# A change to a kernel

A Trainium2 kernel in raw Bass. Each change is traced through the code before it is run; then its result is given, and at the end why.

## The inputs

From the reference program:

~~~python
kernel_name = 'mk_prb_d2_jaxref_r8_79e052'
~~~

The reference program's inputs, by name, type and shape:

~~~text
L0_attn_x: float32 [2, 1024, 256]
L0_attn_A_log: float32 [256, 16]
L0_attn_D_param: float32 [256]
L0_attn_x_proj_w: float32 [160, 256]
L0_attn_dt_proj_w: float32 [256, 128]
L0_attn_dt_proj_b: float32 [256]
L0_ffn_router_w: float32 [8, 256]
L0_ffn_gate_w: float32 [8, 176, 256]
L0_ffn_up_w: float32 [8, 176, 256]
L0_ffn_down_w: float32 [8, 256, 176]
L1_attn_wq_sem: float32 [256, 1024]
L1_attn_wk_sem: float32 [256, 1024]
L1_attn_wq_geo: float32 [256, 1024]
L1_attn_wk_geo: float32 [256, 1024]
L1_attn_wv: float32 [256, 2048]
L1_attn_wo: float32 [2048, 256]
L1_attn_gate_logit: float32 [16]
L1_ffn_gate_w: float32 [60, 256]
L1_ffn_shared_gate_w: float32 [1, 256]
L1_ffn_w13: float32 [60, 352, 256]
L1_ffn_w2: float32 [60, 256, 176]
L1_ffn_se_gate_up_w: float32 [1408, 256]
L1_ffn_se_down_w: float32 [256, 704]
~~~

## The kernel

This version passes the check below. Parts that the changes do not touch are left out, as marked.

~~~python
from contextlib import ExitStack
import numpy as np
import concourse.bass as bass
from concourse import mybir
F32 = mybir.dt.float32
F32R = mybir.dt.float32r
BF16 = mybir.dt.bfloat16
I32 = mybir.dt.int32
U32 = mybir.dt.uint32
ALU = mybir.AluOpType
ACT = mybir.ActivationFunctionType
AX = mybir.AxisListType
P = 128
BATCH, SEQ, D = 2, 1024, 256
T = BATCH * SEQ
NT = T // P
DC = D // P
NG = 4
GT = NT // NG
EPS = 1e-5
STATES, RANK = 16, 128
E0, E1 = 8, 60
# ... lines 23 to 36 left out
HEADS, QK = 16, 64
class Route:
    def __init__(self, tiles_n, slots, result, etab_dram, w13_dram, w2_dram, routed, n_weights):
        self.tiles_n, self.routed, self.n_weights = tiles_n, routed, n_weights
# ... lines 41 to 50 left out
def build(nc, x_in, a_log, d_param, xproj, dtproj, dt_bias, w13_0, w2_0,
          router1, w13_1, w2_1, shared13, shared2, wqk, wv_pairs, wo_h, gate_logit, rope, out):
    ctx = ExitStack()
    with ctx:
        def sb(name, shape, dt=F32):
            return ctx.enter_context(nc.sbuf_tensor(name, shape, dt))
        def sem(name):
            return ctx.enter_context(nc.semaphore(name))
        def dram(name, shape, dt=F32):
            return nc.dram_tensor(name, shape, dt).ap()
        ps = ctx.enter_context(nc.psum_tensor("ps", [P, 8, 512], F32))
# ... lines 62 to 71 left out
        ident_b = sb("ident_b", [P, P], BF16)
        before = sb("before", [P, P], BF16)
        ones_b = sb("ones_b", [P, P], BF16)
        zero_b = sb("zero_b", [P, P], BF16)
# ... lines 76 to 83 left out
        def sb0(name, shape, dt=F32):
            return base0.enter_context(nc.sbuf_tensor(name, shape, dt))
# ... lines 86 to 183 left out
        def sbk(name, shape, dt=F32):
            return ctx1.enter_context(nc.sbuf_tensor(name, shape, dt))
        ctx1 = ExitStack()
        xnr = sbk("xnr", [P, DC, T], F32R)
        xnl = sbk("xnl", [P, DC, T], F32R)
        gsc = sbk("gsc", [P, 2, HEADS])
# ... lines 190 to 200 left out
        def sba(name, shape, dt=F32):
            return att.enter_context(nc.sbuf_tensor(name, shape, dt))
# ... lines 203 to 208 left out
        xnT1 = until_heads.enter_context(nc.sbuf_tensor("xnT1", [P, DC, T], F32))
        until_heads.close()
        qkr = sba("qkr", [P, 2, 2, SEQ], F32R)
        qkl = sba("qkl", [P, 2, 2, SEQ], F32R)
        wraw = sba("wraw", [P, 2, DC, P])
        wr = sba("wr", [P, 2, 2, DC, P], F32R)
        wl = sba("wl", [P, 2, 2, DC, P], F32R)
        wvraw = sba("wvraw", [P, DC, 2 * P])
        wvr = sba("wvr", [P, DC, 2 * P], F32R)
        wvl = sba("wvl", [P, DC, 2 * P], F32R)
        woraw = sba("woraw", [P, D])
        wor = sba("wor", [P, 2, D], F32R)
        wol = sba("wol", [P, 2, D], F32R)
        rope_t = sba("rope_t", [P, 2, SEQ])
        otr = sba("otr", [P, 2 * P], F32R)
        otl = sba("otl", [P, 2 * P], F32R)
        sw = sba("sw", [P, 2, 512])
# ... lines 226 to 232 stand in the diff
        pb = sbo("pb", [P, 2, SEQ])
        v = sbo("v", [P, 8, 2 * P])
        pt = [sbo("pt0", [P, 6, 2 * P]), sbo("pt1", [P, 8, 2 * P])]
        R1 = Route(TILES1, sorted1, result1, etab1, w13_1, w2_1, TILES1, E1)
        route_buffers(R1, 1, E1, K1, lambda n, sh, dt=F32: route_early[n] if n in route_early else sbo(n, sh, dt), E1 + 1,
                            lambda n, sh, dt=F32: kept[n], E1 + 1)
# ... lines 239 to 245 left out
        def sbm(name, shape, dt=F32):
            return over3.enter_context(nc.sbuf_tensor(name, shape, dt))
        ring_buffers(R1, 1, lambda n, sh, dt=F32: early[n] if n in early else sbm(n, sh, dt))
# ... lines 249 to 259 left out
        s_x = [sem(f"x_loaded{g}") for g in range(NG)]
# ... lines 261 to 265 left out
        s_xn = sem("xn_ready")
# ... lines 267 to 294 left out
        s_mask = sem("mask_made")
        s_par1 = sem("params1_loaded")
        s_gate = sem("gate_step")
        s_gact = sem("gate_exp")
        s_xnT1_ps = sem("xn1T_in_psum")
        s_xnT1 = sem("xn1T_copied")
        s_split = sem("xn1_split")
        s_wraw = sem("head_weights_loaded")
        s_wsc = sem("head_weights_scaled")
        s_ws = sem("head_weights_split")
        s_wor = sem("wo_loaded")
        s_wos = sem("wo_split")
        s_rnd = sem("weights_rounded")
        s_wvraw = sem("value_weights_loaded")
        s_wvr = sem("value_weights_rounded")
        s_wvs = sem("value_weights_split")
# ... lines 311 to 316 stand in the diff
        s_b6 = sem("bank6_filled")
        s_otr = sem("output_rounded")
        s_e6 = sem("bank6_taken")
        s_b7 = sem("bank7_filled")
        s_a7 = sem("bank7_swapped")
        s_e7 = sem("bank7_taken")
        s_t2 = sem("rotated")
        s_cols = sem("slot_columns_copied")
        s_staged = sem("token_tile_staged")
        s_rot = sem("rotation_added")
# ... lines 327 to 330 left out
        s_w1 = sem("weights1_step")
        s_w1a = sem("weights1_exp")
        s_xnr = sem("xn1_rounded")
# ... lines 334 to 339 stand in the diff
        s_shs = sem("shared_weights_split")
        s_shgu = sem("shared_gate_up_ready")
        s_sht = sem("shared_tanh_ready")
# ... lines 343 to 348 left out
        def w(eng, s, value):
            if not isinstance(value, int) or value > 0:
                eng.wait_ge(s, value)
# ... lines 352 to 358 left out
        def route_dve(v, r):
            n = [0]
            def step(ins):
                n[0] += 1
                ins.then_inc(r.step, 1)
                v.wait_ge(r.step, n[0])
# ... lines 365 to 385 left out
            v.tensor_tensor(r.cumx[:], r.cum[:], r.m[:], ALU.subtract).then_inc(r.m_ready, 1)
# ... lines 387 to 393 left out
            half = r.E // 2
# ... lines 395 to 407 left out
        def route_pe(pe, r):
            pe.wait_ge(r.m_ready, 1)
            half = r.E // 2
# ... lines 411 to 593 left out
        def shared_splits(g):
            def first():
                g.wait_ge(s_shw, 32)
            def piece(m):
                if m < 2 * DC * 2:
                    sl = (slice(None), m // 4, slice((m % 4) * 352, (m % 4 + 1) * 352))
                    split_piece(g, m, sh_raw13[sl], sh13[0][sl], sh13[1][sl])
                else:
                    sl = (slice(None), slice((m % 2) * 3, (m % 2) * 3 + 3))
# ... lines 603 to 614 left out
        def shared_down(pe, n):
# ... lines 616 to 619 left out
            for tile in range(4):
                bank, cols = total_bank(block, tile)
# ... lines 622 to 647 left out
        def shared_dve(v):
# ... lines 649 to 660 left out
            def add_block(block):
                v.wait_ge(s_shdn, SHC * (block + 1))
                w(v, R1.added, done[0])
                for tile in range(4):
                    i = 4 * block + tile
                    bank, cols = total_bank(block, tile)
# ... lines 667 to 669 left out
            for n in range(UNITS):
# ... lines 671 to 673 left out
                v.scalar_tensor_tensor(sh_ga[0:rows, n % 2], sh_th[0:rows, n % 2], 1.0, ps[0:rows, gate, :], ALU.add, ALU.mult).then_inc(s_shg, 1)
                v.wait_ge(s_shg, n + 1)
                w(v, s_shhr, n - 1)
                v.scalar_tensor_tensor(sh_h[0:rows, n % 2], sh_ga[0:rows, n % 2], 0.5, ps[0:rows, up, :], ALU.mult, ALU.mult).then_inc(s_shh, 1)
# ... lines 678 to 681 left out
                v.tensor_tensor(sh_hl[0:rows, n % 3], sh_h[0:rows, n % 2], sh_hr[0:rows, n % 3].bitcast(F32), ALU.subtract).then_inc(s_shhl, 1)
# ... lines 683 to 702 left out
        def piece_fill(pair, hh, p):
            return second_fill(pair, p) if hh else first_fill(pair, (Q0, K0, Q1, K1_)[p])
# ... lines 705 to 718 left out
        def first_heads(hp):
            return isinstance(hp, int) and hp == 0
        def last_pair(hp):
            return isinstance(hp, int) and hp == PAIRS_H - 1
        def three(pe, out_ap, a_r, a_l, b_r, b_l, start, stop):
# ... lines 724 to 729 stand in the diff
                if qt == 4:
                    w(pe, s_ql, 4 * it + 4)
                if qt == 8:
                    w(pe, s_ql, 4 * it + 6)
                qn = qt % 8
                bank = 2 * (qt % 2)
                for c in range(0, qn + 1, 4):
                    cols = min(4, qn + 1 - c) * P
# ... lines 738 to 759 stand in the diff
                    t0 = b * SEQ + (2 * m + a) * P
                    o = ps[:, 7, a * 2 * P:(a + 1) * 2 * P]
                    for c in range(DC):
                        last = three(pe, o, xnr[:, c, t0:t0 + P], xnl[:, c, t0:t0 + P], wvr[:, c], wvl[:, c], c == 0, c == DC - 1)
                last.then_inc(s_b7, 1)
# ... lines 765 to 779 left out
            def project_out(it, g, slot):
                pe.wait_ge(s_e6, project_fill(it, g) - 1)
                for a in range(2):
# ... lines 783 to 800 stand in the diff
                next_b = ((c + 1) % 4) // 2
                for qt in range(8):
                    transposes(it, qt)
                    if qt < 6:
                        scores(it, qt + 2, hh)
                    elif not last:
                        scores(it, qt + 2, 1 - hh)
                    if qt % 2 == 0:
                        p, g = qt // 2, qt // 2 - 1
                        if not last:
                            if p == 0 and next_b == 0:
                                pe.wait_ge(s_ws, 2 * hp + c // 3 * 2 + (1 - hh) + 1)
# ... lines 813 to 815 left out
                        elif not first(it):
                            if hh == 1:
                                pe.wait_ge(s_e7, value_fill(pair, 3))
                            output(it - 1, 3, 1 - hh)
                    else:
                        g = qt // 2 - 1
                        if g >= 0:
                            if g == 0 and b == 0:
                                pe.wait_ge(s_wos, 2 * hp + hh + 1)
                            project_out(it, g, hh)
                        elif not first(it):
                            project_out(it - 1, 3, 1 - hh)
                        if hh == 0:
                            m = qt // 2
                            if m == 0 and b == 0:
                                pe.wait_ge(s_wvs, hp + 1)
                            values(m, b, value_fill(pair, m))
# ... lines 833 to 838 stand in the diff
                    act.wait_ge(s_T, CHUNKS * it + ci + 1)
                    g = qt // 2
                    if qt % 2 == 0 and j0 == 0:
                        w(act, s_b6, output_fill(it, g - 2) if g >= 2 else output_fill(it - 1, g + 2))
                    cols = slice((qt % 2) * P, (qt % 2 + 1) * P)
                    act.copy(pt[g % 2][:, j0:j1, cols], ps[:, 4 + ci % 2, 0:(j1 - j0) * P].rearrange("p (j q) -> p j q", q=P)).then_inc(s_pl, 1)
            def exp_tile(it, qt, par):
# ... lines 846 to 850 left out
                qn, par = qt % 8, par if qt < 8 else 1 - par
                cols = (qn + 1) * P
# ... lines 853 to 863 stand in the diff
            def output(it, g):
                act.wait_ge(s_b6, output_fill(it, g))
                act.copy(otr[:], ps[:, 6, 0:2 * P]).then_inc(s_otr, 1)
            def softmax_sums(i):
# ... lines 868 to 880 stand in the diff
            exp_tile(0, 0, 0)
            exp_tile(0, 1, 0)
            def body(hp, c, last):
                it, pair, hh = 4 * hp + c, 2 * hp + c // 2, c % 2
                n0 = 4 * (it + 1)
# ... lines 886 to 890 left out
                for qt in range(8):
                    probs(it, qt)
                    if qt % 2 == 0:
                        p = qt // 2
                        if qt > 0 and not last:
                            rounded(n0 + p - 1, p - 1, 1 - hh)
                        elif qt == 0 and not first(it):
                            rounded(4 * it + 3, 3, hh)
# ... lines 899 to 905 stand in the diff
                            exp_tile(it, qt + 2, hh)
                        if qt != 2:
                            take_output(qt)
                    elif qt < 6 or not last:
# ... lines 910 to 926 stand in the diff
                step(last)
# ... lines 928 to 933 stand in the diff
            step(v.tensor_copy(idx_b[:], r.idx[:, :, 0:K1].rearrange("p i k -> p k i")))
            for k in range(K1):
# ... lines 936 to 941 stand in the diff
            step(v.tensor_tensor_scan(r.cum[:].rearrange("p e i -> p (e i)"), r.keep[:].rearrange("p e i -> p (e i)"),
                                      r.m[:].rearrange("p e i -> p (e i)"), 0.0, ALU.mult, ALU.add))
            v.tensor_tensor(r.cumx[:], r.cum[:], r.m[:], ALU.subtract).then_inc(r.m_ready, 1)
            return done
        def route1_ranks(v, done):
            r = R1
            def step(ins):
                done[0] += 1
                ins.then_inc(r.step, 1)
                v.wait_ge(r.step, done[0])
# ... lines 952 to 958 left out
            half = E1 // 2
# ... lines 960 to 967 left out
            def step(ins):
                done[0] += 1
                ins.then_inc(r.step, 1)
                v.wait_ge(r.step, done[0])
            step(v.tensor_tensor(r.prod[:], r.rank[:], r.hot[:, k], ALU.mult))
            step(v.tensor_reduce(r.slotf[:, k, :], r.prod[:].rearrange("p e i -> p i e"), AX.X, ALU.add))
        def route1_table(v, done):
            r = R1
            def step(ins):
                done[0] += 1
                ins.then_inc(r.step, 1)
                v.wait_ge(r.step, done[0])
            v.tensor_copy(r.slot[:], r.slotf[:]).then_inc(r.slots_ready, 1)
# ... lines 981 to 984 left out
        def weights1(v):
            v.wait_ge(s_w1a, NT + 2)
            v.tensor_scalar(R1.weight[:, :, K1], R1.weight[:, :, K1], 1.0, None, ALU.add).then_inc(s_w1, 1)
            v.wait_ge(s_w1, 1)
            v.reciprocal(R1.weight[:, :, K1:6], R1.weight[:, :, K1:6]).then_inc(s_w1, 1)
# ... lines 990 to 1001 stand in the diff
                dve.wait_ge(s_qr, n + 1)
                o = (slice(None), buf, p % 2, slice((p // 2) * 512, (p // 2 + 1) * 512))
                dve.tensor_tensor(qkl[o], t1[:, p % 2, :], qkr[o].bitcast(F32), ALU.subtract).then_inc(s_ql, 1)
            def turned(n, p, bank=7):
                dve.wait_ge(s_a7, n + 1)
                w(dve, s_ql, n - 1)
                dve.tensor_tensor(t1[:, p % 2, :], ps[:, bank, :], rope_t[:, 0, (p // 2) * 512:(p // 2 + 1) * 512], ALU.mult).then_inc(s_e7, 1)
            def values(m, fill):
                dve.wait_ge(s_b7, fill)
                dve.tensor_copy(v[:, 2 * m:2 * m + 2, :].rearrange("p i d -> p (i d)"), ps[:, 7, :]).then_inc(s_e7, 1)
            def output(it, g):
                dve.wait_ge(s_otr, 4 * it + g + 1)
                dve.tensor_tensor(otl[:], ps[:, 6, 0:2 * P], otr[:].bitcast(F32), ALU.subtract).then_inc(s_e6, 1)
            def add_out(it, g, b_out, par):
                dve.wait_ge(s_b6, project_fill(it, g))
                for a in range(2):
                    qn = 2 * g + a
                    i = b_out * 8 + qn
                    last = dve.scalar_tensor_tensor(xr[:, i, :], ps[:, 6, a * D:(a + 1) * D], rinv[:, par, qn:qn + 1], xr[:, i, :], ALU.mult, ALU.add)
                last.then_inc(s_e6, 1)
            def invert(it, g, par):
# ... lines 1023 to 1065 stand in the diff
                prev_b = ((c + 3) % 4) // 2
                n0 = 4 * (it + 1)
                for qt in range(8):
                    if qt < 6 or not last:
                        max_tile(it, qt + 2, hh)
# ... lines 1071 to 1082 left out
                    else:
# ... lines 1084 to 1089 left out
                        if hh == 0:
                            values(qt // 2, value_fill(pair, qt // 2))
                    if first_heads(hp) and c < 2 and qt in (3, 7):
                        route1_slots(dve, routed, 2 * c + qt // 4)
                    if first_heads(hp) and c == 1 and qt == 7:
                        route1_table(dve, routed)
                    if first_heads(hp) and c == 2 and qt == 1:
# ... lines 1097 to 1115 stand in the diff
        def att_pool(g):
            def rotate(it, p, fill):
                n = 4 * it + p
                g.wait_ge(s_a7, n + 1)
                g.tensor_tensor(sw[64:128, p % 2, :], sw[64:128, p % 2, :], rope_t[64:128, 1, (p // 2) * 512:(p // 2 + 1) * 512], ALU.mult).then_inc(s_t2, 1)
                g.wait_ge(s_t2, n + 1)
                g.wait_ge(s_e7, fill)
                g.tensor_tensor(t1[64:128, p % 2, :], t1[64:128, p % 2, :], sw[64:128, p % 2, :], ALU.add).then_inc(s_rot, 1)
            g.wait_ge(s_par1, 64)
# ... lines 1125 to 1130 stand in the diff
                    g.tensor_copy(staged[:], xn[:, bass.ds(tile, 1), :].rearrange("p o d -> p (o d)")).then_inc(s_staged, 1)
                    g.wait_ge(s_staged, tile + 1)
                g.wait_ge(s_cols, 3 * before + 2)
                g.tensor_tensor(fence[:], iota_p[:], iota_p[:], ALU.add).then_inc(s_cols, 1)
# ... lines 1135 to 1141 stand in the diff
                g.wait_ge(s_rot, 4 * it + 4)
                if not first_heads(hp):
                    scatter(2 * hp + c // 2, c % 2, it)
                elif c >= 2:
# ... lines 1146 to 1155 stand in the diff
            def load_qk(h):
                w(sp, s_ws, h)
                sp.dma_start(wraw[:], wqk[bass.ds(h, 1)].rearrange("o p a c n -> (o p) a c n")).then_inc(s_wraw, 16)
            def load_values(hp):
                w(sp, s_wvs, hp)
                sp.dma_start(wvraw[:], wv_pairs[bass.ds(hp, 1)].rearrange("o p c n -> (o p) c n")).then_inc(s_wvraw, 16)
            def load_wo(h):
                w(sp, s_wos, h)
                sp.dma_start(woraw[:], wo_h[bass.ds(h, 1)].rearrange("o p n -> (o p) n")).then_inc(s_wor, 16)
# ... lines 1165 to 1177 left out
        def _(sp):
            for g in range(NG):
                sp.dma_start(xr[:, g * GT:(g + 1) * GT, :],
                             x_in[g * GT * P:(g + 1) * GT * P, :].rearrange("(i p) d -> p i d", p=P)).then_inc(s_x[g], 16)
            sp.wait_ge(s_const, 1)
            zero_fill(sp, R0)
            sp.wait_ge(s_bcc, NG)
# ... lines 1185 to 1187 left out
            def c_row(b, j):
                for q in range(2):
                    it = 2 * j + q
                    w(sp, s_hc, 2 * it - 2)
                    sp.dma_start(crow[:, q, :], c_rows[bass.ds(it - b * STATES, 1), b * SEQ:(b + 1) * SEQ]
                                 .to_broadcast([P, SEQ])).then_inc(s_crow[q], 16)
# ... lines 1194 to 1196 left out
            sp.wait_ge(R0.scattered, 16 * NT)
            experts_sp(sp, R0)
            sp.wait_ge(s_yT_ps, NT // 2)
            sp.dma_start(rw1[:], router1).then_inc(s_par1, 16)
            sp.dma_start(rope_t[:], rope).then_inc(s_par1, 16)
            sp.dma_start(gsc[:, 0, :], gate_logit.to_broadcast([P, HEADS])).then_inc(s_par1, 16)
            sp.dma_start(gsc[:, 1, :], gate_logit.to_broadcast([P, HEADS])).then_inc(s_par1, 16)
# ... lines 1204 to 1214 left out
            for q in range(NG):
                sp.wait_ge(R1.shared_added, (q + 1) * GT)
                sp.wait_ge(R1.added, (q + 1) * GT * K1)
                sp.dma_start(out[q * GT * P:(q + 1) * GT * P, :].rearrange("(i p) d -> p i d", p=P),
                             xr[:, q * GT:(q + 1) * GT, :]).then_inc(s_out, 16)
            sp.wait_ge(s_out, 16 * NG)
            for q in range(RING):
                sp.wait_ge(R1.stored[q], 16 * R1.routed // RING + R1.stored_before)
# ... lines 1223 to 1225 left out
        def _(g):
            n = [0]
            def step(ins):
                n[0] += 1
                ins.then_inc(s_const, 1)
                g.wait_ge(s_const, n[0])
# ... lines 1232 to 1245 left out
            for q in range(NG):
                g.wait_ge(s_var, q + 1)
                g.tensor_tensor(stat[:, 1, q * GT:(q + 1) * GT], stat[:, 0, q * GT:(q + 1) * GT],
                                neg_half[:, q * GT:(q + 1) * GT], ALU.pow).then_inc(s_rstd, 1)
            route_pool(g, R0)
            def weigh(b, j):
                for q in range(2):
                    it = 2 * j + q
                    g.wait_ge(s_crow[q], 16 * (j + 1))
                    for c in range(DC):
                        g.wait_ge(s_scan, 2 * it + c + 1)
                        w(g, s_ysum, 2 * it + c - 3)
                        g.tensor_tensor(hc[:, q, c], state[:, q, c], crow[:, q], ALU.mult).then_inc(s_hc, 1)
            state_pairs(g, weigh)
            g.wait_ge(R0.scattered, 16 * NT)
            experts_pool(g, R0)
            gather_pool(g, R0, range(GT))
            for q in range(NG):
                if q < NG - 1:
                    gather_pool(g, R0, range((q + 1) * GT, (q + 2) * GT))
# ... lines 1266 to 1278 stand in the diff
            gather_pool(g, R1, range(NT))
        N_CONST = 10
        @block.vector
        def _(v):
            def ln(layer):
                def statistics(q):
                    sl = slice(q * GT, (q + 1) * GT)
                    n = 2 * (layer * NG + q)
                    if layer == 0:
                        v.wait_ge(s_x[q], 16)
                    else:
                        gather_dve(v, R0, range(q * GT, (q + 1) * GT))
                        v.wait_ge(R0.added, GT * (q + 1))
                    for i in range(q * GT, (q + 1) * GT):
                        last = v.bn_stats(bn[:, i, :], xr[:, i, :])
                    last.then_inc(s_ln, 1)
                    v.wait_ge(s_ln, n + 1)
                    for i in range(q * GT, (q + 1) * GT):
                        last = v.bn_aggr(mean_var[:, i, :], bn[:, i, :])
                    last.then_inc(s_ln, 1)
                    v.wait_ge(s_ln, n + 2)
                    v.tensor_scalar(stat[:, 0, sl], mean_var[:, sl, 1], EPS, None, ALU.add).then_inc(s_var, 1)
                def normalise(q):
                    v.wait_ge(s_rstd, layer * NG + q + 1)
                    for i in range(q * GT, (q + 1) * GT):
                        last = v.tensor_scalar(xn[:, i, :], xr[:, i, :], mean_var[:, i, 0:1], stat[:, 1, i:i + 1], ALU.subtract, ALU.mult)
                    last.then_inc(s_xn, 1)
                for q in range(NG):
# ... lines 1307 to 1312 stand in the diff
            for q in range(NG):
                v.wait_ge(s_xb, q + 1)
                v.tensor_copy(bcT[:, q * 512:(q + 1) * 512], ps[0:BCR, 6 + q % 2, :]).then_inc(s_bcc, 1)
# ... lines 1316 to 1322 left out
            v.tensor_tensor(R0.weight[:, :, 0], R0.top[:, :, 1], R0.top[:, :, 0], ALU.subtract).then_inc(s_w0, 1)
            for p in range(BATCH * DC):
# ... lines 1325 to 1327 left out
                for k in range(4):
                    v.wait_ge(s_spa, 5 * p + 2 + k)
                    w(v, s_sp, 4 * p + k)
                    v.scalar_tensor_tensor(quads[k], quads[k], FLOORS[k], quads[k - 1] if k else ex, ALU.add, ALU.mult).then_inc(s_sp, 1)
                v.wait_ge(s_sp, 4 * p + 4)
                v.scalar_tensor_tensor(delta[:, c, cols], quads[3], LEAD, pos, ALU.mult, ALU.add).then_inc(s_delta, 1)
                if c == DC - 1:
                    for n in range(b * (TB // 2), (b + 1) * (TB // 2)):
                        v.wait_ge(s_dlT, n + 1)
                        v.tensor_tensor(dxT[:, 2 * n:2 * n + 2, :], ps[:, 6 + n % 2, :].rearrange("p (a d) -> p a d", a=2),
                                        xn[:, 2 * n:2 * n + 2, :], ALU.mult).then_inc(s_dxT, 1)
            v.wait_ge(s_w0, 2)
            v.tensor_scalar(R0.weight[:, :, 0], R0.weight[:, :, 1], 1.0, None, ALU.add).then_inc(s_w0, 1)
# ... lines 1341 to 1343 left out
            def scan(it, q, c):
# ... lines 1345 to 1347 left out
                v.tensor_tensor_scan(state[:, q, c], decay[:, q, c],
                                     ps[:, 4 + 2 * c:6 + 2 * c, :].rearrange("p a t -> p (a t)"), 0.0,
                                     ALU.mult, ALU.add).then_inc(s_scan, 1)
            def last_block(b, it, q):
                w(v, s_dbx, 2 * it - 2)
                v.tensor_scalar(dbxT[:, q, TB - 1, :], dxT[:, b * TB + TB - 1, :], b_col[:, b * TB + TB - 1, bass.ds(it - b * STATES, 1)],
                                None, ALU.mult).then_inc(s_dbxL, 1)
# ... lines 1355 to 1363 left out
            def take_sums(b):
                for c in range(DC):
                    v.wait_ge(s_ysum, 2 * (b + 1) * STATES + c - 1)
                    v.scalar_tensor_tensor(delta[:, c, b * SEQ:(b + 1) * SEQ], xnT[:, c, b * SEQ:(b + 1) * SEQ],
                                           dpar[:, c:c + 1], ps[:, 2 * c:2 * c + 2, :].rearrange("p a t -> p (a t)"),
                                           ALU.mult, ALU.add).then_inc(s_yT, 1)
# ... lines 1370 to 1380 left out
            for i in range(NT // 2):
                v.wait_ge(s_yT_ps, i + 1)
                v.tensor_tensor(xr[:, 2 * i:2 * i + 2, :], xr[:, 2 * i:2 * i + 2, :],
                                ps[:, i % 2, :].rearrange("p (a d) -> p a d", a=2), ALU.add).then_inc(s_yadd, 1)
# ... lines 1385 to 1391 stand in the diff
                ins.then_inc(s_gate, 1)
                v.wait_ge(s_gate, gs[0])
            v.wait_ge(s_gact, 1)
            gstep(v.tensor_scalar(gsc[:], gsc[:], 1.0, None, ALU.add))
# ... lines 1396 to 1401 stand in the diff
            experts_dve(v, R1)
            shared_dve(v)
        @block.scalar
        def _(act):
# ... lines 1406 to 1411 left out
            act.activation(alog[:], alog[:], ACT.Exp).then_inc(s_aneg, 1)
            act.wait_ge(s_aneg, 1)
            act.mul(aneg[:], alog[:], -1.0).then_inc(s_aneg, 1)
            for q in range(NG + 1):
# ... lines 1416 to 1420 left out
                if q:
                    act.wait_ge(s_xd, q)
                    act.copy(dtT[:, (q - 1) * 512:q * 512], ps[:, 4 + (q - 1) % 2, :]).then_inc(s_xdc, 1)
            act.wait_ge(s_const, N_CONST + 4)
            for p in range(BATCH * DC):
# ... lines 1426 to 1433 left out
                act.activation(ex, ex, ACT.Exp, scale=-1.0).then_inc(s_spa, 1)
# ... lines 1435 to 1439 left out
            act.activation(R0.weight[:, :, 1], R0.weight[:, :, 0], ACT.Exp).then_inc(s_w0, 1)
            act.wait_ge(s_aneg, 2)
            act.wait_ge(s_col, 1)
            def terms(b, j):
                for q in range(2):
# ... lines 1445 to 1454 left out
                    for c in range(DC):
                        w(act, s_scan, 2 * it + c - 3)
                        act.activation(decay[:, q, c], delta[:, c, b * SEQ:(b + 1) * SEQ], ACT.Exp,
# ... lines 1458 to 1465 stand in the diff
                        last = act.copy(xnT1[:, c, q * 512:(q + 1) * 512], ps[:, (q % 2) * 2 + c, :])
                    last.then_inc(s_xnT1, 1)
                    for c in range(DC):
                        last = act.copy(xnr[:, c, q * 512:(q + 1) * 512], ps[:, (q % 2) * 2 + c, :])
# ... lines 1470 to 1479 stand in the diff
        @block.tensor
        def _(pe):
            pe.wait_ge(s_const, N_CONST)
            for q in range(NG + 1):
                if q < NG:
                    pe.wait_ge(s_xn, q + 1)
# ... lines 1486 to 1515 left out
            pe.wait_ge(s_xdc, NG)
            for p in range(2):
                dt_piece(p)
            pe.wait_ge(s_bcc, NG)
# ... lines 1520 to 1587 left out
            for q in range(NG + 1):
                if q < NG:
                    pe.wait_ge(s_xn, NG + q + 1)
                    if q >= 2:
                        pe.wait_ge(s_xnr, q - 1)
                    for c in range(DC):
                        for i in range(GT):
                            last = pe.transpose(ps[:, (q % 2) * 2 + c, i * P:(i + 1) * P], xn[:, q * GT + i, c * P:(c + 1) * P], ident[:])
                    last.then_inc(s_xnT1_ps, 1)
                if q:
# ... lines 1598 to 1608 stand in the diff
                shared_gate_up(pe, 0)
            experts_pe(pe, R1, first_shared)
            shared_pe(pe)
def layouts(v):
# ... lines 1613 to 1624 left out
    q = np.concatenate([heads(v['L1_attn_wq_sem'], QK), heads(v['L1_attn_wq_geo'], QK)], axis=3)
    k = np.concatenate([heads(v['L1_attn_wk_sem'], QK), heads(v['L1_attn_wk_geo'], QK)], axis=3)
    wv = v['L1_attn_wv'].reshape(DC, P, HEADS // 2, 2 * P).transpose(2, 1, 0, 3)
    half = QK // 2
# ... lines 1629 to 1655 left out
~~~

## The check

Each version is built for the chip and then run in the instruction-level simulator with its race detector on. The run must end, and the outputs must be finite and agree with the reference within bounds. A version can fail by a data race, a semaphore race, a deadlock, NaN or inf, wrong values, a read of memory that it has not written, or a refusal by the build. The simulator fills memory that was never written with NaN and refuses most reads of bytes that still belong to an earlier tile. The race detector takes semaphore waits and drains, with what follows from them, as order. Queue order serves between TensorE's matmuls and transposes, except in the row-tile case below; on another engine it does not order a compute instruction's write after an earlier compute instruction's read, whatever the distance. It also counts as data races, when nothing orders them, two engines on one PSUM bank and 32-partition quadrant, reads included; two matmuls from different row tiles of one tiling mode into one bank and quadrant; and two Pool instructions in which different Q7 cores both read or both write the same 16 partitions, the cores being counted from each operand's start partition. A wait on an engine's compute instruction covers its earlier compute instructions. Most reads of SBUF or PSUM bytes last written under another tensor's name are refused, padding included.

## Change 1, to the kernel above

~~~diff
--- before.py
+++ after.py
@@ -226,7 +226,7 @@
         slot_cols = sba("slot_cols", [P, 2], U32)
         staged = sba("staged", [P, D])
         fence = sba("fence", [P, 1])
-        maskb = sba("maskb", [P, P], BF16)
+        mask = sba("mask", [P, P])
         over = ExitStack()
         def sbo(name, shape, dt=F32):
             return over.enter_context(nc.sbuf_tensor(name, shape, dt))
@@ -311,6 +311,7 @@
         s_wor2 = sem("wo_rounded")
         s_S = sem("scores_ready")
         s_max = sem("max_ready")
+        s_masked = sem("scores_masked")
         s_exp = sem("exp_ready")
         s_T = sem("probs_transposed")
         s_pl = sem("probs_copied")
@@ -334,6 +335,7 @@
         s_logit = sem("logits1_copied")
         s_top = sem("top_differences_ready")
         s_rank = sem("ranks1_taken")
+        s_kept = sem("scan_mask_made")
         R1.shared_added = sem('shared_added')
         s_shw = sem("shared_weights_loaded")
         s_shr = sem("shared_weights_rounded")
@@ -724,6 +726,13 @@
             pe.matmul(out_ap, a_r, b_r, start=start, stop=False)
             pe.matmul(out_ap, a_l, b_r, start=False, stop=False)
             return pe.matmul(out_ap, a_r, b_l, start=False, stop=stop)
+        FIRST_BANK = (6, 7, 0, 1)
+        def query_key(pe, p, target_b, slot, bank):
+            which, half = p % 2, p // 2
+            sl = slice(target_b * SEQ + half * 512, target_b * SEQ + half * 512 + 512)
+            for c in range(DC):
+                last = three(pe, ps[:, bank, :], wr[:, slot, which, c], wl[:, slot, which, c], xnr[:, c, sl], xnl[:, c, sl], c == 0, c == DC - 1)
+            last.then_inc(s_b7, 1)
         def att_pe(pe):
             def scores(it, qt, buf):
                 w(pe, s_exp, 8 * it + qt - 1)
@@ -738,22 +747,11 @@
                     o = ps[:, bank + c // 4, 0:cols]
                     qs = slice(qn * P, (qn + 1) * P)
                     ks = slice(c * P, c * P + cols)
-                    last = three(pe, o, qkr[:, buf, 0, qs], qkl[:, buf, 0, qs], qkr[:, buf, 1, ks], qkl[:, buf, 1, ks],
-                                 True, qn // 4 != c // 4)
-                    if qn // 4 == c // 4:
-                        last = pe.matmul(ps[:, bank + c // 4, (qn - c) * P:(qn - c + 1) * P], ident_b[:], maskb[:], start=False, stop=True)
+                    last = three(pe, o, qkr[:, buf, 0, qs], qkl[:, buf, 0, qs], qkr[:, buf, 1, ks], qkl[:, buf, 1, ks], True, True)
                 last.then_inc(s_S, 1)
             def piece(p, target_b, slot, fill):
                 w(pe, s_e7, fill - 1)
-                query_key(p, target_b, slot, 7)
-            def query_key(p, target_b, slot, bank):
-                which, half = p % 2, p // 2
-                sl = slice(target_b * SEQ + half * 512, target_b * SEQ + half * 512 + 512)
-                for c in range(DC):
-                    last = three(pe, ps[:, bank, :], wr[:, slot, which, c], wl[:, slot, which, c], xnr[:, c, sl], xnl[:, c, sl], c == 0, c == DC - 1)
-                last.then_inc(s_b7, 1)
-            def first_piece(p):
-                query_key(p, 0, 0, p)
+                query_key(pe, p, target_b, slot, 7)
             def values(m, b, fill):
                 pe.wait_ge(s_e7, fill - 1)
                 for a in range(2):
@@ -783,18 +781,16 @@
                     sl = slice(a * P, (a + 1) * P)
                     last = three(pe, ps[:, 6, a * D:(a + 1) * D], otr[:, sl], otl[:, sl], wor[:, slot], wol[:, slot], True, True)
                 last.then_inc(s_b6, 1)
-            pe.wait_ge(s_ws, 1)
             pe.wait_ge(s_xnr, NG)
-            for p in range(4):
-                pe.wait_ge(s_split, p // 2 + 1)
-                first_piece(p)
+            pe.wait_ge(s_split, 2)
+            for p in range(2, 4):
+                query_key(pe, p, 0, 0, FIRST_BANK[p])
             route_pe(pe, R1)
-            pe.wait_ge(s_split, NG)
-            pe.wait_ge(s_mask, 1)
             pe.wait_ge(s_ql, 4)
             scores(0, 0, 0)
             scores(0, 1, 0)
             pe.wait_ge(s_rank, 1)
+            pe.wait_ge(s_split, NG)
             def body(hp, c, last):
                 it, pair = 4 * hp + c, 2 * hp + c // 2
                 b, hh = c // 2, c % 2
@@ -833,6 +829,11 @@
             heads_loop(pe, body)
             output(ITS - 1, 3, 1)
             project_out(ITS - 1, 3, 1)
+        def swap(act, n, p, fill, bank=7):
+            act.wait_ge(s_b7, fill)
+            w(act, s_rot, n - 1)
+            act.copy(sw[64:96, p % 2, :], ps[96:128, bank, :])
+            act.copy(sw[96:128, p % 2, :], ps[64:96, bank, :]).then_inc(s_a7, 1)
         def att_act(act):
             def probs(it, qt):
                 for ci, j0, j1 in chunks(qt):
@@ -853,11 +854,6 @@
                 bank = 2 * (qt % 2)
                 act.activation(pb[:, qt % 2, 0:cols], ps[:, bank:bank + 2, :].rearrange("p a n -> p (a n)")[:, 0:cols], ACT.Exp,
                                bias=negmax[:, par, qn:qn + 1], accum_out=rowsum[:, par, qn:qn + 1]).then_inc(s_exp, 1)
-            def swap(n, p, fill, bank=7):
-                act.wait_ge(s_b7, fill)
-                w(act, s_rot, n - 1)
-                act.copy(sw[64:96, p % 2, :], ps[96:128, bank, :])
-                act.copy(sw[96:128, p % 2, :], ps[64:96, bank, :]).then_inc(s_a7, 1)
             def rounded(n, p, buf):
                 act.wait_ge(s_rot, n + 1)
                 act.copy(qkr[:, buf, p % 2, (p // 2) * 512:(p // 2 + 1) * 512], t1[:, p % 2, :]).then_inc(s_qr, 1)
@@ -868,13 +864,15 @@
                 act.activation(soft[:], R1.logit[:, i, 0:E1], ACT.Exp, bias=neg_top[:, i:i + 1],
                                accum_out=R1.weight[:, i, 5:6]).then_inc(s_w1a, 1)
                 act.wait_ge(s_w1a, i + 1)
-            for p in range(4):
-                swap(p, p, p + 1, p)
-                if p == 0:
-                    act.wait_ge(s_split, NG)
-                    act.wait_ge(s_top, 2)
-                for i in range(4 * p, 4 * p + 4):
-                    softmax_sums(i)
+            act.wait_ge(s_split, NG)
+            for p in range(2):
+                rounded(p, p, 0)
+            for p in range(2, 4):
+                swap(act, p, p, p + 1, FIRST_BANK[p])
+            act.wait_ge(s_top, 2)
+            for i in range(NT):
+                softmax_sums(i)
+            for p in range(2, 4):
                 rounded(p, p, 0)
             act.activation(R1.weight[:, :, 0:K1], R1.weight[:, :, 0:K1], ACT.Exp).then_inc(s_w1a, 1)
             act.activation(R1.weight[:, :, K1], R1.logit[:, :, E1], ACT.Exp, scale=-1.0).then_inc(s_w1a, 1)
@@ -899,7 +897,7 @@
                         if qt == 6 and not last:
                             exp_tile(it, 8, hh)
                         if not last:
-                            swap(n0 + p, p, piece_fill(pair, hh, p))
+                            swap(act, n0 + p, p, piece_fill(pair, hh, p))
                         if qt == 2:
                             take_output(qt)
                         if qt < 6:
@@ -910,17 +908,21 @@
                         exp_tile(it, qt + 2, hh)
             heads_loop(act, body)
             output(ITS - 1, 3)
-        def route1_start(v):
+        def token_differences(v, q):
+            sl = slice(q * 512, (q + 1) * 512)
+            v.wait_ge(s_xnr, q + 1)
+            v.tensor_tensor(xnl[:, :, sl], xnT1[:, :, sl], xnr[:, :, sl].bitcast(F32), ALU.subtract).then_inc(s_split, 1)
+        def route1_start(v, while_indices):
             r, done = R1, [0]
             def step(ins):
                 done[0] += 1
                 ins.then_inc(r.step, 1)
                 v.wait_ge(r.step, done[0])
-            step(v.memset(r.keep[:], 1.0))
-            step(v.memset(r.keep[:, :, 0:1], 0.0))
             step(v.memset(r.ecmp[:], 1.0))
             step(v.tensor_copy(iota_b[:], iota_e[:]))
             for q in range(NG):
+                if q == NG - 1:
+                    token_differences(v, q)
                 v.wait_ge(s_logit, q + 1)
                 for i in range(q * GT, (q + 1) * GT):
                     last = v.max(r.top[:, i, :], r.logit[:, i, 0:E1])
@@ -928,6 +930,7 @@
                 for i in range(q * GT, (q + 1) * GT):
                     last = v.max_index(r.idx[:, i, :], r.top[:, i, :], r.logit[:, i, 0:E1])
                 step(last)
+            v.wait_ge(s_kept, 2)
             v.tensor_scalar(neg_top[:], r.top[:, :, 0], -1.0, None, ALU.mult).then_inc(s_top, 1)
             v.tensor_tensor(r.weight[:, :, 0:K1], r.top[:, :, 0:K1], r.top[:, :, 0:1].to_broadcast([P, NT, K1]),
                             ALU.subtract).then_inc(s_top, 1)
@@ -936,6 +939,7 @@
                 last = v.tensor_tensor(r.hot[:, k], iota_b[:].unsqueeze(2).to_broadcast([P, E1, NT]),
                                        idx_b[:, k].unsqueeze(1).to_broadcast([P, E1, NT]), ALU.is_equal)
             step(last)
+            while_indices()
             step(v.tensor_tensor(r.m[:], r.hot[:, 0], r.hot[:, 1], ALU.add))
             for k in range(2, K1):
                 step(v.tensor_tensor(r.m[:], r.m[:], r.hot[:, k], ALU.add))
@@ -990,12 +994,35 @@
             v.wait_ge(s_w1, 2)
             v.tensor_tensor(R1.weight[:, :, 0:K1], R1.weight[:, :, 0:K1], R1.weight[:, :, 5:6].to_broadcast([P, NT, K1]), ALU.mult).then_inc(s_w1, 1)
             v.wait_ge(s_w1, 3)
+        def split_qk(v, h, slot):
+            v.wait_ge(s_wraw, (h + 1) * 16)
+            for part in range(2):
+                sl = slice(part * QK, (part + 1) * QK)
+                last = v.tensor_scalar(wraw[:, 0, :, sl], wraw[:, 0, :, sl], gsc[:, part, bass.ds(h, 1)], None, ALU.mult)
+            last.then_inc(s_wsc, 1)
+            v.wait_ge(s_wsc, h + 1)
+            v.tensor_copy(wr[:, slot], wraw[:]).then_inc(s_rnd, 1)
+            v.wait_ge(s_rnd, h + 1)
+            v.tensor_tensor(wl[:, slot], wraw[:], wr[:, slot].bitcast(F32), ALU.subtract).then_inc(s_ws, 1)
+        def split_values(v, hp):
+            v.wait_ge(s_wvraw, (hp + 1) * 16)
+            v.tensor_copy(wvr[:], wvraw[:]).then_inc(s_wvr, 1)
+            v.wait_ge(s_wvr, hp + 1)
+            v.tensor_tensor(wvl[:], wvraw[:], wvr[:].bitcast(F32), ALU.subtract).then_inc(s_wvs, 1)
+        def split_wo(v, h, slot):
+            v.wait_ge(s_wor, (h + 1) * 16)
+            v.tensor_copy(wor[:, slot], woraw[:]).then_inc(s_wor2, 1)
+            v.wait_ge(s_wor2, h + 1)
+            v.tensor_tensor(wol[:, slot], woraw[:], wor[:, slot].bitcast(F32), ALU.subtract).then_inc(s_wos, 1)
         def att_dve(dve):
             def max_tile(it, qt, par):
                 qn, par = qt % 8, par if qt < 8 else 1 - par
                 cols = (qn + 1) * P
                 bank = 2 * (qt % 2)
                 dve.wait_ge(s_S, 8 * it + qt + 1)
+                diagonal = ps[:, bank + qn // 4, (qn % 4) * P:(qn % 4 + 1) * P]
+                dve.tensor_tensor(diagonal, diagonal, mask[:], ALU.add).then_inc(s_masked, 1)
+                dve.wait_ge(s_masked, 8 * it + qt + 1)
                 dve.tensor_reduce(negmax[:, par, qn:qn + 1], ps[:, bank:bank + 2, :].rearrange("p a n -> p (a n)")[:, 0:cols], AX.X, ALU.max,
                                   negate=True).then_inc(s_max, 1)
             def rest(n, p, buf):
@@ -1023,43 +1050,23 @@
                 dve.wait_ge(s_exp, 8 * it + 4 * g + 4)
                 dve.reciprocal(rinv[:, par, 4 * g:4 * g + 4], rowsum[:, par, 4 * g:4 * g + 4]).then_inc(s_rinv, 1)
                 dve.wait_ge(s_rinv, 2 * it + g + 1)
-            def split_qk(h, slot):
-                dve.wait_ge(s_wraw, (h + 1) * 16)
-                for part in range(2):
-                    sl = slice(part * QK, (part + 1) * QK)
-                    last = dve.tensor_scalar(wraw[:, 0, :, sl], wraw[:, 0, :, sl], gsc[:, part, bass.ds(h, 1)], None, ALU.mult)
-                last.then_inc(s_wsc, 1)
-                dve.wait_ge(s_wsc, h + 1)
-                dve.tensor_copy(wr[:, slot], wraw[:]).then_inc(s_rnd, 1)
-                dve.wait_ge(s_rnd, h + 1)
-                dve.tensor_tensor(wl[:, slot], wraw[:], wr[:, slot].bitcast(F32), ALU.subtract).then_inc(s_ws, 1)
-            def split_values(hp):
-                dve.wait_ge(s_wvraw, (hp + 1) * 16)
-                dve.tensor_copy(wvr[:], wvraw[:]).then_inc(s_wvr, 1)
-                dve.wait_ge(s_wvr, hp + 1)
-                dve.tensor_tensor(wvl[:], wvraw[:], wvr[:].bitcast(F32), ALU.subtract).then_inc(s_wvs, 1)
-            def split_wo(h, slot):
-                dve.wait_ge(s_wor, (h + 1) * 16)
-                dve.tensor_copy(wor[:, slot], woraw[:]).then_inc(s_wor2, 1)
-                dve.wait_ge(s_wor2, h + 1)
-                dve.tensor_tensor(wol[:, slot], woraw[:], wor[:, slot].bitcast(F32), ALU.subtract).then_inc(s_wos, 1)
-            split_qk(0, 0)
-            routed = route1_start(dve)
-            turned(0, 0, 0)
-            turned(1, 1, 1)
-            split_values(0)
+            turned(0, 0, FIRST_BANK[0])
+            turned(1, 1, FIRST_BANK[1])
+            token_differences(dve, 2)
+            def second_pieces():
+                rest(0, 0, 0)
+                turned(2, 2, FIRST_BANK[2])
+                rest(1, 1, 0)
+                turned(3, 3, FIRST_BANK[3])
+            routed = route1_start(dve, second_pieces)
             route1_ranks(dve, routed)
-            rest(0, 0, 0)
-            turned(2, 2, 2)
-            rest(1, 1, 0)
-            turned(3, 3, 3)
-            split_wo(0, 0)
             rest(2, 2, 0)
             rest(3, 3, 0)
+            dve.wait_ge(s_mask, 2)
             max_tile(0, 0, 0)
             max_tile(0, 1, 0)
-            split_qk(1, 1)
-            split_wo(1, 1)
+            split_qk(dve, 1, 1)
+            split_wo(dve, 1, 1)
             def body(hp, c, last):
                 it, pair = 4 * hp + c, 2 * hp + c // 2
                 b, hh = c // 2, c % 2
@@ -1097,19 +1104,19 @@
                         weights1(dve)
                     if qt == 3 and c == 2 and not last_pair(hp):
                         dve.wait_ge(s_b7, piece_fill(pair - 1, 1, 3))
-                        split_qk(2 * hp + 2, 0)
+                        split_qk(dve, 2 * hp + 2, 0)
                     if qt == 1 and c == 3 and not last_pair(hp):
                         dve.wait_ge(s_b7, first_fill(pair, V67))
-                        split_qk(2 * hp + 3, 1)
+                        split_qk(dve, 2 * hp + 3, 1)
                     if qt == 3 and c == 3 and not last_pair(hp):
                         dve.wait_ge(s_b7, first_fill(pair, V67))
-                        split_values(hp + 1)
+                        split_values(dve, hp + 1)
                     if qt == 5 and c == 3 and not last_pair(hp):
                         dve.wait_ge(s_b6, project_fill(it - 1, 3))
-                        split_wo(2 * hp + 2, 0)
+                        split_wo(dve, 2 * hp + 2, 0)
                     if qt == 3 and c == 0 and not first(it):
                         dve.wait_ge(s_b6, project_fill(it - 1, 3))
-                        split_wo(2 * hp + 1, 1)
+                        split_wo(dve, 2 * hp + 1, 1)
             heads_loop(dve, body)
             output(ITS - 1, 3)
             add_out(ITS - 1, 3, 1, 1)
@@ -1125,6 +1132,7 @@
             for p in range(4):
                 rotate(0, p, p + 1)
             def scatter(tile, part, before):
+                w(g, R1.scattered, 32 * before)
                 g.tensor_tensor(fence[:], iota_p[:], iota_p[:], ALU.add).then_inc(s_cols, 1)
                 g.tensor_copy(slot_cols[:].unsqueeze(2), R1.slot[:, 2 * part:2 * part + 2, bass.ds(tile, 1)]).then_inc(s_cols, 1)
                 if part == 0:
@@ -1135,7 +1143,6 @@
                 for k in range(2):
                     g.indirect_dma_start(R1.slots, bass.IndirectOffsetOnAxis(ap=slot_cols[:, k:k + 1], axis=0),
                                          staged[:], None).then_inc(R1.scattered, 16)
-                g.wait_ge(R1.scattered, 32 * before + 32)
                 g.wait_ge(s_cols, 3 * before + 3)
             def body(hp, c, last):
                 it = 4 * hp + c
@@ -1146,10 +1153,11 @@
                     if c == 2:
                         g.wait_ge(R1.zeroed, 16 * R1.zero_dmas)
                         g.wait_ge(R1.slots_ready, 1)
-                    for part in range(2):
-                        scatter(c - 2, part, 2 * (c - 2) + part)
-                if not last:
-                    for p in range(4):
+                    scatter(c - 2, 0, 2 * (c - 2))
+                for p in range(4):
+                    if p == 2 and first_heads(hp) and c >= 2:
+                        scatter(c - 2, 1, 2 * (c - 2) + 1)
+                    if not last:
                         rotate(it + 1, p, piece_fill(2 * hp + c // 2, c % 2, p))
             heads_loop(g, body)
         def att_sp(sp):
@@ -1266,13 +1274,12 @@
                 g.wait_ge(s_var, NG + q + 1)
                 g.tensor_tensor(stat[:, 1, q * GT:(q + 1) * GT], stat[:, 0, q * GT:(q + 1) * GT],
                                 neg_half[:, q * GT:(q + 1) * GT], ALU.pow).then_inc(s_rstd, 1)
-            for q in range(NG):
-                sl = slice(q * 512, (q + 1) * 512)
-                g.wait_ge(s_xnr, q + 1)
-                g.tensor_tensor(xnl[:, :, sl], xnT1[:, :, sl], xnr[:, :, sl].bitcast(F32), ALU.subtract).then_inc(s_split, 1)
-            g.affine_select(out=maskb[:], in_=zero_b[:], compare_op=ALU.is_ge, fill=-1e9, base=0,
+            g.wait_ge(s_xn, 2 * NG)
+            g.memset(mask[:], 0.0).then_inc(s_mask, 1)
+            g.wait_ge(s_mask, 1)
+            g.affine_select(out=mask[:], in_=mask[:], compare_op=ALU.is_ge, fill=-1e9, base=0,
                             pattern=[[-1, P]], channel_multiplier=1).then_inc(s_mask, 1)
-            g.wait_ge(s_mask, 1)
+            g.wait_ge(s_mask, 2)
             att_pool(g)
             g.wait_ge(s_e6, ALL_OUTPUTS)
             experts_pool(g, R1, shared_splits(g))
@@ -1307,6 +1314,8 @@
                     statistics(q)
                     if q:
                         normalise(q - 1)
+                    if layer == 1 and q >= 2:
+                        token_differences(v, q - 2)
                 normalise(NG - 1)
             ln(0)
             v.wait_ge(s_const, N_CONST)
@@ -1385,7 +1394,6 @@
             experts_dve(v, R0)
             v.wait_ge(s_yadd, NT // 2)
             v.wait_ge(R1.zeroed, 16 * R1.zero_dmas)
-            ln(1)
             gs = [0]
             def gstep(ins):
                 gs[0] += 1
@@ -1396,6 +1404,13 @@
             gstep(v.reciprocal(gsc[:], gsc[:]))
             gstep(v.tensor_scalar(gsc[:, 1, :], gsc[:, 1, :], -1.0, 1.0, ALU.mult, ALU.add))
             gstep(v.tensor_scalar(gsc[:], gsc[:], QK ** -0.5, None, ALU.mult))
+            split_qk(v, 0, 0)
+            split_values(v, 0)
+            split_wo(v, 0, 0)
+            v.memset(R1.keep[:], 1.0).then_inc(s_kept, 1)
+            v.wait_ge(s_kept, 1)
+            v.memset(R1.keep[:, :, 0:1], 0.0).then_inc(s_kept, 1)
+            ln(1)
             att_dve(v)
             v.wait_ge(s_e6, ALL_OUTPUTS)
             v.wait_ge(s_e7, ALL_BANK7)
@@ -1458,8 +1473,13 @@
                                        scale=aneg[:, c, bass.ds(n, 1)]).then_inc(s_dec, 1)
             state_pairs(act, terms)
             experts_act(act, R0)
+            act.wait_ge(s_par1, 64)
+            act.activation(gsc[:], gsc[:], ACT.Exp, scale=-1.0).then_inc(s_gact, 1)
             act.wait_ge(R1.zeroed, 16 * R1.zero_dmas)
             for q in range(NG + 1):
+                if q == NG - 1:
+                    for p in range(2):
+                        swap(act, p, p, p + 1, FIRST_BANK[p])
                 if q < NG:
                     act.wait_ge(s_xnT1_ps, q + 1)
                     for c in range(DC):
@@ -1470,10 +1490,8 @@
                     last.then_inc(s_xnr, 1)
                 if q:
                     act.wait_ge(R1.logits_ready, q)
-                    act.copy(R1.logit[:, (q - 1) * GT:q * GT, :], ps[:, 3 + q, 0:GT * (E1 + 1)]
+                    act.copy(R1.logit[:, (q - 1) * GT:q * GT, :], ps[:, 5 - q % 2, 0:GT * (E1 + 1)]
                              .rearrange("p (i e) -> p i e", e=E1 + 1)).then_inc(s_logit, 1)
-            act.wait_ge(s_par1, 64)
-            act.activation(gsc[:], gsc[:], ACT.Exp, scale=-1.0).then_inc(s_gact, 1)
             att_act(act)
             experts_act(act, R1)
             shared_act(act)
@@ -1598,11 +1616,18 @@
                     if q == 1:
                         pe.wait_ge(s_par1, 64)
                     pe.wait_ge(s_xnT1, q)
+                    if q >= 3:
+                        pe.wait_ge(s_logit, q - 2)
                     for i in range((q - 1) * GT, q * GT):
                         for c in range(DC):
-                            last = pe.matmul(ps[:, 3 + q, (i % GT) * (E1 + 1):(i % GT + 1) * (E1 + 1)], xnT1[:, c, i * P:(i + 1) * P],
+                            last = pe.matmul(ps[:, 5 - q % 2, (i % GT) * (E1 + 1):(i % GT + 1) * (E1 + 1)], xnT1[:, c, i * P:(i + 1) * P],
                                              rw1[:, c, :], start=c == 0, stop=c == DC - 1)
                     last.then_inc(R1.logits_ready, 1)
+                if q == 2:
+                    pe.wait_ge(s_ws, 1)
+                    pe.wait_ge(s_split, 1)
+                    for p in range(2):
+                        query_key(pe, p, 0, 0, FIRST_BANK[p])
             att_pe(pe)
             def first_shared():
                 pe.wait_ge(s_shs, SHARED_SPLITS)
~~~

### Trace

1. Hunks in order.
- `maskb` BF16 [P,P] becomes `mask` F32 (+256 B per partition).
- New semaphores `s_masked`, `s_kept`.
- `query_key` is hoisted, with `FIRST_BANK = (6, 7, 0, 1)`.
- `scores` loses its mask matmul.
- `att_pe` issues only pieces 2 and 3; its `s_split, NG` wait moves after `s_rank`.
- `swap` is hoisted; `att_act` is reordered.
- `token_differences` moves from Pool to DVE. `route1_start` takes a callback, and the `keep` memsets leave it.
- `split_*` are hoisted and first used before `ln(1)`.
- `max_tile` adds `mask` in PSUM.
- `scatter` waits at its start instead of its end, and first-pair scatters interleave with `rotate`.
- Pool builds the mask after `s_xn`.
- The gate exp moves ahead on ACT. Logits go to bank `5 - q % 2`. PE issues pieces 0 and 1 at q == 2.

2. Does the new DVE work inside `ln(1)` deadlock? At q=2 DVE runs `normalise(1)`, then `token_differences(0)`, which waits `s_xnr` 1. ACT gives it in trip 0 after `s_xnT1_ps` 1, which PE gives after `s_xn` NG+1, that is `normalise(0)` at DVE q=1. At q=3, `token_differences(1)` waits `s_xnr` 2. PE trip 1 needs `s_xn` NG+2, given at DVE q=2. Both waits are served by earlier work.

3. PE at q=2 waits `s_xn` NG+3, from `normalise(2)`, which DVE issues before `token_differences(1)`. It then sends logits to bank 5, waits `s_ws` 1 (DVE, before `ln(1)`) and `s_split` 1, and writes banks 6 and 7. ACT at q=3 runs the two swaps on `s_b7` 1 and 2 before its `s_xnT1_ps` 4 wait; PE signalled both at the end of q=2. No cycle.

4. PSUM banks in that loop. Transposes use 0,1 / 2,3 / 0,1 / 2,3. Logits use 4, 5, 4, 5. The reuse of bank 4 at q=3 waits `s_logit` 1, and of bank 5 at q=4 waits `s_logit` 2. ACT makes those copies in trips 1 and 2. Banks 6 and 7 no longer hold logits. PE has waited for ACT's `s_xnT1` 2 and DVE's `s_xn`, and both follow their engine's R0 expert work. Pieces 2 and 3 in banks 0 and 1 come after `s_xnr` NG, so ACT has read the q=2 transposes.

5. Are the operands of the first pieces ready? Pieces 0 and 1 read tokens 0..511, so `s_split` 1 suffices. Pieces 2 and 3 read 512..1023, so `s_split` 2 suffices. Later `body` reads everything, after `pe.wait_ge(s_split, NG)`. `wr` and `wl` slot 0 are covered by `s_ws` 1. The later value and output weights keep their waits `s_wvs, hp + 1` and `s_wos, 2 * hp + hh + 1`.

6. Does `att_dve` meet `att_act`? DVE: `turned(0)`, `turned(1)` on `s_a7` 1, 2 (ACT loop); difference 2 on `s_xnr` 3; inside `route1_start`, difference 3 on `s_xnr` 4, making `s_split` 4. ACT: `s_split` 4, `rounded(0)`, `rounded(1)` on `s_rot` 1, 2 (Pool, after `s_e7` 1, 2), then swaps 2 and 3, with `s_b7` 3, 4 from PE. Only then does it wait `s_top` 2, which DVE gives before `while_indices`. DVE's `rest(0)` needs `s_qr` 1, and `turned(2)` needs `s_a7` 3 and `s_ql` 1. All precede ACT's `s_top` wait or come from `rest(0)`. `rest(2)` needs `s_qr` 3, after the softmax sums, which no longer need DVE. `route_pe` waits `m_ready` while DVE finishes; PE already issued pieces 2 and 3.

7. Do `route_pe` banks clash with the pieces? Its bank lines are left out. Yet `m_ready` follows `while_indices()`, and there all four `turned` calls waited on `s_a7`. Both readers of 6, 7, 0, 1 are therefore done. Scores on banks 0..3 wait `s_ql` 4.

8. Ring reuse of `t1` and `sw`, p=2: `swap` waits `s_rot` 1, so the rotation that read `sw[:,0]` is over. `turned(2)` waits `s_ql` 1, after `rest(0)`, which itself waited for `rounded(0)` through `s_qr` 1. Pool's `rotate` waits `s_a7` 3 and `s_e7` 3. The counts agree.

9. `xnT1` is freed before `qkr` is allocated (both 16384 B). Can `rounded(0)` overwrite live `xnT1`? ACT waits `s_split` 4, after all DVE readers, and has passed `logits_ready` 4, after the PE readers. This closes for `xnT1`. Other occupants of `until_heads`, if any, would stand in lines left out. `rounded(0)` is now earlier than the route masks, so an occupant such as a route buffer would matter; the printed lines do not show one.

10. The mask. Pool memsets it, waits `s_mask` 1, runs `affine_select` in place, and DVE waits `s_mask` 2 before `max_tile(0,0,0)`. The add has one PSUM input, one SBUF input and an fp32 PSUM output; the Trainium skill's PSUM page allows one PSUM tensor input and 4-byte writes. The diagonal is `bank + qn // 4`, column `(qn % 4) * P`. For qt=5 that is bank 3, columns 128..255, matching the old `(qn - c) * P` with c=4.

11. `s_masked` counts: calls come as 1, 2, then body qt=0 gives 3, and it=1, qt=0 gives 8+2+1=11, after ten. The wait orders the reduce. The earlier reduce of the same bank precedes this write through `s_max`, ACT's exp, `s_exp`, PE and `s_S`. ACT's exp waits on the max of the masked scores. Masked entries near -1e9 give exp 0, finite.

12. `scatter`. Before n waits `32 * n`, all earlier increments, then rewrites `slot_cols` and `staged`. First pair: before = 0, 1 at c=2 and 2, 3 at c=3; hp=1 starts at 4. The two DMAs in flight are waited on only by a full total. `rotate` between them touches neither buffer.

13. The last scatter has lost its completion wait on Pool. Before reading `R1.slots`, SP must order itself on `R1.scattered`; that line is left out, as is the placement of expert buffers over `staged`. An open exposure, not a shown fault.

14. Earlier writes: `wr`, `wl`, `wvr`, `wol` and `keep` now precede `ln(1)`, and `xnl` starts inside it, while R0 gathers run. `rope_t`, just beyond `wol`, was already loaded by SP without waiting for `ln(1)`, which suggests that the region is free. The placement of `keep` and of the gather buffers is left out. `gsc` is ready: `s_gact` follows ACT's `s_par1, 64`, and the four `gstep` calls precede `split_qk`. `keep` has its own `s_kept` waits.

15. Weighing. Counts, banks and cross-engine waits all close in the printed code. The riskiest new access is ACT's early write of `qkr` over `xnT1`, closed by `act.wait_ge(s_split, NG)`. What remains is a race or clobber through unseen overlays (steps 9, 13, 14). The forecast is that the version passes, with a data race as the likeliest alternative.

Verdict before the run: it passes the check (chance of passing: 64 in 100).

### Result

The version failed with a data race.

~~~text
RaceCondition: Serialization hazard (Pool instruction with Q7 core 4 reading SBUF partitions 64-79 then Pool instruction with Q7 core 0 reading SBUF partitions 64-79): the earlier instruction completes at semaphore $146 >= 32 and engine Pool has only waited for $146 >= 0 when the current instruction issues; two Q7 cores both reading, or both writing, the same 16 SBUF partitions at the same time can corrupt data and hang the Pool engine (seen on trn2 hardware). Make the Pool engine wait for the earlier instruction's completion before it issues the current one.
Earlier instruction:
I-1135 :  PL DMACopy out=[dt.float32@sorted1_set:[[256, 15872], [1, 256]]] in=[dt.float32@staged_set:[[256, 128], [1, 256]], dt.uint32@slot_cols_set+1:[[2, 128], [1, 1]], R[Pool_last_index_1133]] queue=qPoolDynamic mode=Copy oob_is_err=True cce_op=AluOpType.bypass single_packet=False ant_dge_precooked=False  update:S[scattered1]+=16
Current instruction:
I-1138 :  PL TensorTensor wait:S[bank7_swapped]>=13 out=[dt.float32@sw_set+65536:[[1024, 64], [1, 512]]] in=[dt.float32@sw_set+65536:[[1024, 64], [1, 512]], dt.float32@rope_t_set+132096:[[2048, 64], [1, 512]]] op=AluOpType.mult  update:S[rotated]++1
~~~

## Trying a fix

The message names `slot_cols`/`staged` DMA I-1135, completing at `scattered1` ($146) 32, and `rotate`'s multiply I-1138. The DMA has core 4 reading partitions 64-79; the multiply's operands start at partition 64, so core 0 reads them. I-1138 waits for `bank7_swapped` 13: n = 12, p = 0, right after `scatter(0, 0, 0)` at c = 2. The change dropped `g.wait_ge(R1.scattered, 32 * before + 32)` from the end of `scatter`; its start wait comes after the rotations. The full count must precede any rotation, in every pair, so the repair restores it inside `scatter`, making the start wait redundant. The same slip reversed: the interleaved `scatter` at p == 2 starts its full-width fence without waiting for rotation p = 1, whose count is 4 * (it + 1) + 2 = 4 * it + 6.

~~~diff
--- before.py
+++ after.py
@@ -1133,5 +1133,4 @@
                 rotate(0, p, p + 1)
             def scatter(tile, part, before):
-                w(g, R1.scattered, 32 * before)
                 g.tensor_tensor(fence[:], iota_p[:], iota_p[:], ALU.add).then_inc(s_cols, 1)
                 g.tensor_copy(slot_cols[:].unsqueeze(2), R1.slot[:, 2 * part:2 * part + 2, bass.ds(tile, 1)]).then_inc(s_cols, 1)
@@ -1144,4 +1143,5 @@
                     g.indirect_dma_start(R1.slots, bass.IndirectOffsetOnAxis(ap=slot_cols[:, k:k + 1], axis=0),
                                          staged[:], None).then_inc(R1.scattered, 16)
+                g.wait_ge(R1.scattered, 32 * before + 32)
                 g.wait_ge(s_cols, 3 * before + 3)
             def body(hp, c, last):
@@ -1157,4 +1157,5 @@
                 for p in range(4):
                     if p == 2 and first_heads(hp) and c >= 2:
+                        g.wait_ge(s_rot, 4 * it + 6)
                         scatter(c - 2, 1, 2 * (c - 2) + 1)
                     if not last:
~~~

Each scatter now ends with its two DMAs and its fence complete, so no rotation meets them on another core. The new `s_rot` wait is met by rotations p = 0 and 1 just issued, with counts 4 * it + 5 and 4 * it + 6, so it cannot block on later work. Scatter waits only on Pool's own work and DMAs. The remaining risk lies in later faults that this one hid, such as overlays in left-out lines. Chance of passing: 85 in 100.

The patched version passed the check.

The run confirms that the three edits together pass the check; it was not made on a chip, and no run tested the `s_rot` wait alone. The patch cures the fault and does not merely quiet the check. It gives up the overlap of the scatter DMAs with the rotations, while the first pair's interleaving stays. The printed code shows no further place to mend.

## Why change 1 failed

Here both read. The rule comes from the message and the stated check. Before the change, the full-count wait at the end of `scatter` gave that order, and the body's `s_rot` wait gave it for rotations followed by a scatter.

A chip would be exposed too: the message reports the hazard on trn2 hardware, and the Trainium skill's GPSIMD page says consecutive Pool instructions are no barrier between cores.

The trace in hindsight. Step 12 went wrong. It tested the moved wait only against buffer reuse and closed with "`rotate` between them touches neither buffer". That assumed different buffers make Pool instructions independent. The start partitions were printed: `sw[64:128, ...]` in `rotate`, `staged[:]` and `slot_cols[:, k:k + 1]` in `scatter`.

The same step missed the reverse junction, `rotate` p=1 followed by `scatter` part 1. The body's only `g.wait_ge(s_rot, 4 * it + 4)` does not cover it.

Step 13 noticed the lost completion wait but considered only SP's read of `R1.slots` and overlays of `staged`. The patched version has that wait back. Step 7 says all four `turned` calls lie inside `while_indices()`; two precede `route1_start`, though its conclusion stands. Step 15 left out order within Pool. It put the remaining risk in unseen overlays, while the fault stood in printed lines.

To carry over. When a wait between Pool instructions is moved or Pool work is interleaved, compare the operands' start partitions across each new junction, an indirect DMA's index included. Where different cores both read, or both write, the same 16 partitions, require a wait on the earlier completion or an explicit drain even if the tensors differ.
